# Forward pass of a two-layer graph transformer with mixture-of-experts feed-forward

A Trainium2 kernel in raw Bass, and a series of changes to it. Each change is traced through the code, then its result is given.

The kernel keeps 625 nodes of 512 features on chip, as five row tiles of 125 nodes or as four feature blocks of 128, and takes them through graph aggregation, attention and expert feed-forward layers. Each engine runs its own program, and hand-placed semaphores order them. The tensor engine takes the eight PSUM banks in rotation through `claim`, which waits until the tile eight places earlier has been read, and `psum_full` counts the finished tiles. The last stage is a run-time loop over the active experts: banks 5 to 7 hold hidden blocks, which the scalar engine turns into `hb` with Silu, and banks 0 to 4 accumulate the output, which the vector engine adds to `x`. Expert weights arrive in four chunks that are reloaded for the next expert as they are consumed.

## The inputs

The reference program's inputs, by name, type and shape:

~~~text
x: float32 [625, 512]
src: int32 [10000]
dst: int32 [10000]
edge_type_2: int32 [10000]
L0_gnn_basis1: float32 [30, 512, 512]
L0_gnn_att1: float32 [2, 30]
L0_gnn_gate_w1: float32 [2, 512, 1]
L0_gnn_root1: float32 [512, 512]
L0_gnn_bias1: float32 [512]
L0_gnn_basis2: float32 [30, 512, 512]
L0_gnn_att2: float32 [2, 30]
L0_gnn_gate_w2: float32 [2, 512, 1]
L0_gnn_root2: float32 [512, 512]
L0_gnn_bias2: float32 [512]
L0_mix_kqv_w: float32 [512, 1536]
L0_mix_kqv_b: float32 [1536]
L0_mix_proj_w: float32 [512, 512]
L0_mix_proj_b: float32 [512]
L0_mix_n1_g: float32 [512]
L0_mix_n1_b: float32 [512]
L0_mix_n2_g: float32 [512]
L0_mix_n2_b: float32 [512]
L0_mix_mlp_w1: float32 [512, 512]
L0_mix_mlp_b1: float32 [512]
L0_mix_mlp_w2: float32 [512, 512]
L0_mix_mlp_b2: float32 [512]
L0_mix_w: float32 [256, 512]
L0_ffn_router_w: float32 [64, 512]
L0_ffn_w1: float32 [128, 512]
L0_ffn_b1: float32 [128]
L0_ffn_w2: float32 [512, 128]
L0_ffn_b2: float32 [512]
L1_gnn_norm1_g: float32 [512]
L1_gnn_norm1_b: float32 [512]
L1_gnn_norm2_g: float32 [512]
L1_gnn_norm2_b: float32 [512]
L1_gnn_W_conv: float32 [512, 512]
L1_gnn_b_conv: float32 [512]
L1_gnn_Wq: float32 [512, 512]
L1_gnn_Wk: float32 [512, 512]
L1_gnn_Wv: float32 [512, 512]
L1_gnn_Wo: float32 [512, 512]
L1_gnn_proj: float32 [256, 64]
L1_mix_w_qkv: float32 [1536, 512]
L1_mix_w_proj: float32 [512, 512]
L1_mix_b_proj: float32 [512]
L1_ffn_Wg: float32 [512, 8]
L1_ffn_bg: float32 [8]
L1_ffn_W1: float32 [8, 512, 2048]
L1_ffn_b1: float32 [8, 2048]
L1_ffn_W2: float32 [8, 2048, 512]
L1_ffn_b2: float32 [8, 512]
~~~

## The kernel

This version passes the check below. Parts that the changes do not touch are left out, as marked.

~~~python
import concourse.bass as bass
from concourse import mybir
from contextlib import ExitStack
N = 625
H = 512
NE = 10000
P = 125
TT = N // P
KT = H // 128
ET = NE // P
EP = ET // 2
NB = 30
M = 256
E0 = 64
CAP = 512
F0 = 128
E1, F1 = 8, 2048
HEADS, DH = 8, 64
NA = 128
HALF = ((0, 312), (312, 313))
ROW = TT * H
COLW = 626
SLOT = 2624
COLS = [("n1_g", 4), ("n1_b", 4), ("kq_b", 8), ("n2_g", 4), ("n2_b", 4), ("mlp_b1", 4), ("bias1", 4),
        ("ffn_b1", 1), ("b_conv", 4), ("g1", 4), ("b1n", 4), ("g2", 4), ("b2n", 4), ("b_proj", 4)]
COL_AT, _at = {}, 0
for _n, _c in COLS:
    COL_AT[_n] = _at
    _at += _c
NCOLS = _at
ROWS = {"v_b": 0, "proj_b": 1, "mlp_b2": 2, "bias2": 3, "ffn_b2": 4}
PSUM_ORDER = [("xnT", 5), ("hT", 5), ("rng", 1), ("A", 20),
              ("kq", 16), ("v", 5), ("wk", 3), ("xdk", 1), ("wq", 3), ("xdq", 1),
              ("qpT", 5), ("kptv", 2), ("ks", 1), ("D", 1), ("yT", 8), ("proj", 5), ("h2T", 5), ("m1", 8), ("m2", 5),
              ("gate1", 1), ("Z1", 16), ("h1T", 8), ("gate2", 1), ("h1r", 5), ("Z2", 16), ("o2", 5),
              ("xfT", 5), ("rt", 1), ("hf", 2), ("pos", 1), ("fy", 5),
              ("AnT", 7), ("xn2T", 5), ("xbr", 5), ("agg", 8), ("conv", 8),
              ("aq", 1), ("ak", 1), ("av", 1), ("ad", 1), ("uk", 4), ("uq", 4), ("kv", 3), ("qfT", 4),
              ("at", 2), ("atT", 1), ("ha", 1),
              ("xq", 8), ("xk", 5), ("xv", 5), ("xkv", 1), ("xo", 8), ("xp", 8), ("x3r", 5),
              ("xeT", 5), ("el", 1), ("en", 1), ("combT", 2), ("eb2", 5)]
TILE0, _at = {}, 0
for _n, _c in PSUM_ORDER:
    TILE0[_n] = _at
    _at += _c
NTILES = dict(PSUM_ORDER)
def gps_two_layers(nc, I, out):
    f32, f16, i32 = mybir.dt.float32, mybir.dt.float16, mybir.dt.int32
    ALU, ACT, AX = mybir.AluOpType, mybir.ActivationFunctionType, mybir.AxisListType
    ctx = ExitStack()
    with ctx:
        def sb(name, shape, dt=f32):
            return ctx.enter_context(nc.sbuf_tensor(name, shape, dt))
        sems = {}
        def S(name):
            if name not in sems:
                sems[name] = ctx.enter_context(nc.semaphore(name))
            return sems[name]
        slot = [sb(f"slot{i}", [128, SLOT]) for i in range(8)]
        weights = sb("weights", [128, 20736])
        AT = sb("AT", [P, 2, TT, N])
        bank = [ctx.enter_context(nc.psum_tensor(f"bank{i}", [128, 512], f32)) for i in range(8)]
# ... lines 63 to 76 left out
        edges = sb("edges", [P, 3, ET], i32)
        small = sb("small", [128, 1024])
        rng_i = sb("rng_i", [1, 16], i32)
        el_i = sb("el_i", [1, 16], i32)
        def row(s):
            return slot[s][0:P, 0:ROW].rearrange("p (j n) -> p j n", j=TT)
        def col(s):
            return slot[s][:, 0:KT * COLW].rearrange("p (k t) -> p k t", k=KT)
        def wmat(at, k=KT, n=H):
            return weights[:, at:at + k * n].rearrange("p (k n) -> p k n", k=k)
        def rowvec(name):
            return slot[7][0:P, ROWS[name] * H:(ROWS[name] + 1) * H]
        def colvec(name, k):
            return cols[:, COL_AT[name] + k:COL_AT[name] + k + 1]
# ... lines 91 to 142 left out
        qp = slot[4][0:P, TT * M:2 * TT * M].rearrange("p (j m) -> p j m", j=TT)
        qpT = slot[6][:, 0:2 * COLW].rearrange("p (c t) -> p c t", c=2)
        kptvT = slot[6][:, 1252:1252 + 1024].rearrange("p (c n) -> p c n", c=2)
        xdk, xdq, ksum, rD = small[0:P, 960:965], small[0:P, 965:970], small[:, 970:972], small[0:P, 972:977]
        hfT = slot[3][:, 0:N]
        HEAD_ORDER = [0, 2, 1, 3, 4, 6, 5, 7]
        def ub(stage, h):
            at = HEAD_ORDER.index(h)
            return B(stage, at // 2)[:, M * (at % 2):M * (at % 2) + M]
        def table(s, i, e):
            return slot[s][0:P, TT * e * i:TT * e * (i + 1)].rearrange("p (j e) -> p j e", j=TT)
        rtp, eexp = table(6, 1, E0), small[0:P, 40:45]
        iota_e = sb("iota_e", [128, E0])
        def B(stage, n=0):
            return bank[(TILE0[stage] + n) % 8]
        freed = {}
        for name, count in PSUM_ORDER:
            for n in range(count):
                freed[TILE0[name] + n] = (name, n + 1)
        for n in range(4):
            freed[TILE0["uk"] + n] = ("uk", 2 * n + 2)
            freed[TILE0["uq"] + n] = ("uq", 2 * n + 2)
        for n in range(3):
            freed[TILE0["wk"] + n] = ("wk", min(2 * n + 2, TT))
            freed[TILE0["wq"] + n] = ("wq", min(2 * n + 2, TT))
        def filled(stage, count):
            return TILE0[stage] + count
        def claim(pe, stage, n=0):
            g = TILE0[stage] + n
            if g >= 8:
                name, value = freed[g - 8]
                pe.wait_ge(S(name + "_out"), value)
            return B(stage, n)
        block = ctx.enter_context(nc.Block())
        @block.sync
        def _(sp):
            def load(dst, src, name):
                sp.dma_start(dst, src).then_inc(S(name), 16)
            load(x, I["x"].rearrange("(j p) n -> p j n", p=P), "x_in")
            load(edges[:, :, :], I["edges"], "edges_in")
            load(att[:, :, :, :], I["att"].partition_broadcast(128), "att_in")
            for l in range(2):
                b = I[f"L0_gnn_basis{l + 1}"].rearrange("b (k p) n -> b p k n", p=128)
                done = S(f"w{l}_sum")
                for u in range(2):
                    if l == 1:
                        sp.wait_ge(S("w0_sum"), 4 * 14 + 2 * u + 2)
                    load(basis[u], b[u], f"basis_in{u}")
                with sp.Fori(1, NB // 2) as p:
                    for u in range(2):
                        sp.wait_ge(done, 4 * p + (2 * u - 2))
                        sp.dma_start(basis[u], b[bass.ds(2 * p + u, 1)].rearrange("o p k n -> (o p) k n")).then_inc(S(f"basis_in{u}"), 16)
            sp.wait_ge(S("w1_sum"), 4 * 15)
            load(Wq, I["L1_gnn_Wq"].rearrange("(k p) n -> p k n", p=128), "Wqkvo_in")
            load(Wk, I["L1_gnn_Wk"].rearrange("(k p) n -> p k n", p=128), "Wqkvo_in")
            sp.wait_ge(S("psum_full"), filled("h1T", 8))
            load(Wv, I["L1_gnn_Wv"].rearrange("(k p) n -> p k n", p=128), "Wqkvo_in")
            load(Wo, I["L1_gnn_Wo"].rearrange("(k p) n -> p k n", p=128), "Wqkvo_in")
            sp.wait_ge(S("psum_full"), filled("o2", 5))
            load(W_conv, I["L1_gnn_W_conv"].rearrange("(k p) n -> p k n", p=128), "Wconv_in")
            load(projT[0:64, :], I["projT"], "projT_in")
            load(projT[64:128, :], I["projT"], "projT_in")
            load(w_qkv, I["w_qkvT"].rearrange("(k p) n -> p k n", p=128), "wqkv_in")
            load(w_proj2, I["w_projT"].rearrange("(k p) n -> p k n", p=128), "wproj_in")
            load(Wg, I["L1_ffn_Wg"].rearrange("(k p) n -> p k n", p=128), "Wg_in")
            load(small[0:P, 0:E1], I["L1_ffn_bg"].partition_broadcast(P), "Wg_in")
            load(eb1[:, :], I["eb1"], "eb_in")
            sp.wait_ge(S("psum_full"), filled("ha", 1))
            load(eb2, I["L1_ffn_b2"], "eb_in")
            sp.wait_ge(S("elist"), 1)
            sp.wait_ge(S("psum_full"), filled("xp", 8))
            n_act = sp.value_load(el_i[0:1, 8:9], min_val=2, max_val=E1)
            w1v = I["L1_ffn_W1"].rearrange("e (k p) f -> e p k f", p=128)
            w2v = I["L1_ffn_W2"].rearrange("e (f p) n -> e p f n", p=128)
            def load_chunk(e, c):
                sp.dma_start(ew1[c], w1v[bass.ds(e, 1), :, :, 512 * c:512 * c + 512].rearrange("o p k f -> (o p) k f")).then_inc(S(f"ew_in{c}"), 16)
                sp.dma_start(ew2[c], w2v[bass.ds(e, 1), :, 4 * c:4 * c + 4, :].rearrange("o p f n -> (o p) f n")).then_inc(S(f"ew_in{c}"), 16)
            e = sp.value_load(el_i[0:1, 0:1], min_val=0, max_val=E1 - 1)
            for c in range(4):
                load_chunk(e, c)
            with sp.Fori(0, n_act - 1) as it:
                e = sp.value_load(el_i[0:1, bass.ds(it + 1, 1)], min_val=0, max_val=E1 - 1)
                for c in range(4):
                    sp.wait_ge(S("y_mm"), 16 * it + 4 * c + 5)
                    load_chunk(e, c)
            sp.wait_ge(S("result"), 1)
            sp.dma_start(out.rearrange("(j p) n -> p j n", p=P), x).then_inc(S("stored"), 16)
            sp.wait_ge(S("stored"), 16)
        @block.gpsimd
        def _(pool):
            step = [0]
            def link(ins):
                step[0] += 1
                ins.then_inc(S("pool_step"), 1)
                pool.wait_ge(S("pool_step"), step[0])
            link(pool.memset(ident[:, :], 0.0))
            link(pool.memset(ones[:, :], 1.0))
            link(pool.memset(zero[:, :], 0.0))
            link(pool.memset(halfsum[:, :], 0.5))
            link(pool.memset(eps[:, 0:1], 1e-5))
            link(pool.memset(eps[:, 1:2], 1e-3))
            link(pool.memset(eps[:, 2:3], -0.5))
            link(pool.affine_select(out=ident[:, :], in_=ident[:, :], compare_op=ALU.not_equal, fill=1.0,
                                    base=0, pattern=[[-1, 128]], channel_multiplier=1))
            link(pool.affine_select(out=tri[:, :], in_=ones[0:P, 0:P], compare_op=ALU.is_gt, fill=0.0,
                                    base=0, pattern=[[1, P]], channel_multiplier=-1))
            link(pool.affine_select(out=halfsum[:, 0:1], in_=halfsum[:, 0:1], compare_op=ALU.is_ge, fill=0.0,
                                    base=63, pattern=[[0, 1]], channel_multiplier=-1))
            link(pool.affine_select(out=halfsum[:, 1:2], in_=halfsum[:, 1:2], compare_op=ALU.is_ge, fill=0.0,
                                    base=-64, pattern=[[0, 1]], channel_multiplier=1))
            link(pool.iota(iota_src, pattern=[[1, N]], base=0, channel_multiplier=0, allow_small_or_imprecise_dtypes=True))
            link(pool.iota(iota_e[:, :], pattern=[[1, E0]], base=0, channel_multiplier=0, allow_small_or_imprecise_dtypes=True))
            pool.iota(iota_dst, pattern=[[1024, 2], [1, P]], base=0, channel_multiplier=0,
                      allow_small_or_imprecise_dtypes=True).then_inc(S("consts"), 1)
            pool.wait_ge(S("rows_in"), 16 * len(ROWS))
            for j in range(TT):
                pool.wait_ge(S("v_out"), j + 1)
                pool.tensor_tensor(row(3)[:, j, :], row(3)[:, j, :], rowvec("v_b"), ALU.add).then_inc(S("vrow"), 1)
            pool.wait_ge(S("vrow"), 5)
            pool.wait_ge(S("psum_full"), filled("kptv", 2))
            for j in range(TT):
                pool.tensor_tensor(row(3)[:, j, :], row(3)[:, j, :], rowvec("proj_b"), ALU.add).then_inc(S("vb"), 1)
            for j in range(TT):
                pool.wait_ge(S("proj_out"), j + 1)
                pool.wait_ge(S("vb"), j + 1)
                pool.tensor_tensor(row(4)[:, j, :], row(4)[:, j, :], row(3)[:, j, :], ALU.add).then_inc(S("y_row"), 1)
            link(pool.tensor_tensor(rowvec("mlp_b2"), rowvec("mlp_b2"), rowvec("bias2"), ALU.add))
            pool.wait_ge(S("xn_row"), 5)
            for j in range(TT):
                link(pool.tensor_tensor(x[:, j, :], x[:, j, :], rowvec("mlp_b2"), ALU.add))
            pool.wait_ge(S("y_row"), 5)
            for j in range(TT):
                pool.tensor_tensor(x[:, j, :], x[:, j, :], row(4)[:, j, :], ALU.add).then_inc(S("x_y"), 1)
            for j in range(TT):
                pool.wait_ge(S("m2_out"), j + 1)
                pool.wait_ge(S("x_y"), j + 1)
                pool.tensor_tensor(x[:, j, :], x[:, j, :], row(5)[:, j, :], ALU.add).then_inc(S("x_mix"), 1)
            pool.wait_ge(S("psum_full"), filled("Z2", 16))
            pool.tensor_tensor(AT0, AT0, AT1, ALU.add).then_inc(S("A_sum"), 1)
            pool.wait_ge(S("ak_out"), 1)
            pool.tensor_tensor(sq_ak, akT, akT, ALU.mult).then_inc(S("a_sq"), 1)
            pool.wait_ge(S("aq_out"), 1)
            pool.tensor_tensor(sq_aq, aqT, aqT, ALU.mult).then_inc(S("a_sq"), 1)
            pool.wait_ge(S("kmax"), 1)
            pool.partition_all_reduce(amax_kr, amax_k, 128, bass.bass_isa.ReduceOp.max).then_inc(S("kmax_all"), 1)
        @block.scalar
        def _(act):
            def load(dst, src, name):
                act.dma_start(dst, src).then_inc(S(name), 16)
            step = [0]
            def link(ins):
                step[0] += 1
                ins.then_inc(S("act_step"), 1)
                act.wait_ge(S("act_step"), step[0])
            def sqrt_for(n, e):
                act.wait_ge(S("ln_var"), n + 1)
                act.activation(sd[:, :] if e == 2 else sd[0:P, :], mv[0:P, :, 1:2].rearrange("p j o -> p (j o)"), ACT.Sqrt,
                               bias=eps[0:P, e:e + 1]).then_inc(S("ln_std"), 1)
            def copy_out(stage, n, dst, src, func=ACT.Copy, **kw):
                act.wait_ge(S("psum_full"), filled(stage, n + 1))
                act.activation(dst, src, func, **kw).then_inc(S(stage + "_out"), 1)
            def transposed(stage, dst):
                for j in range(TT):
                    copy_out(stage, j, dst[:, :, P * j:P * j + P], B(stage, j)[:, 0:KT * P].rearrange("p (k t) -> p k t", k=KT))
# ... lines 307 to 320 left out
            for j in range(TT):
                act.wait_ge(S("psum_full"), filled("hT", j + 1))
                for k in range(KT):
                    ins = act.activation(col(4)[:, k, P * j:P * j + P], B("hT", j)[:, P * k:P * k + P], ACT.Identity,
# ... lines 325 to 340 left out
            def exps(w, xd, dst, xdv):
                copy_out(xd, 0, xdv, B(xd)[0:P, 0:TT])
                act.wait_ge(S(xd + "_out"), 1)
                for j in range(TT):
                    act.wait_ge(S("psum_full"), filled(w, j // 2 + 1))
                    act.activation(dst[:, j, :], B(w, j // 2)[0:P, M * (j % 2):M * (j % 2) + M], ACT.Exp,
                                   bias=xdv[:, j:j + 1]).then_inc(S(w + "_out"), 1)
            exps("wk", "xdk", kp, xdk)
            act.wait_ge(S("sqk"), 1)
# ... lines 350 to 365 left out
            for j in range(TT):
                act.wait_ge(S("psum_full"), filled("h2T", j + 1))
                for k in range(KT):
                    ins = act.activation(col(5)[:, k, P * j:P * j + P], B("h2T", j)[:, P * k:P * k + P], ACT.Identity,
# ... lines 370 to 379 left out
            act.wait_ge(S("y_row"), 5)
            act.wait_ge(S("psum_full"), filled("h2T", 5))
            act.wait_ge(S("x_y"), 5)
            for j in range(TT):
                for r in range(2):
                    act.activation(row(3 + r)[:, j, :], xn[:, j, :], ACT.Copy, scale=gates[:, 0, j, r:r + 1]).then_inc(S("xg1"), 1)
            act.wait_ge(S("x_mix"), 5)
            for l, (Z, last) in enumerate((("Z1", "h1T"), ("Z2", "o2"))):
                if l == 1:
# ... lines 389 to 393 left out
                    for j in range(TT):
                        act.wait_ge(S("psum_full"), filled("h1r", j + 1))
                        for r in range(2):
                            ins = act.activation(row(3 + r)[:, j, :], B("h1r", j)[0:P, :], ACT.Copy, scale=gates[:, 1, j, r:r + 1])
# ... lines 398 to 413 left out
            act.wait_ge(S("bn_var"), 1)
            act.activation(sd[:, 0:KT], mv[:, 0:KT, 1:2].rearrange("p j o -> p (j o)"), ACT.Sqrt, bias=eps[:, 0:1]).then_inc(S("bn_std"), 1)
            for k in range(KT):
                act.wait_ge(S("bn1"), k + 1)
                act.activation(col(3)[:, k, 0:N], col(3)[:, k, 0:N], ACT.Identity, bias=colvec("b1n", k)).then_inc(S("xbT"), 1)
            for j in range(TT):
                copy_out("xbr", j, row(4)[:, j, :], B("xbr", j)[0:P, :])
# ... lines 421 to 426 left out
            SC = float(DH) ** -0.25
# ... lines 428 to 432 left out
            for h in HEAD_ORDER:
                act.activation(ke[:, h, :], ub("uk", h), ACT.Exp, bias=abias_k[:, h:h + 1]).then_inc(S("uk_out"), 1)
            act.wait_ge(S("qbias"), 1)
            for h in HEAD_ORDER:
                act.activation(qe[:, h, :], ub("uq", h), ACT.Exp, bias=abias_q[:, h:h + 1]).then_inc(S("uq_out"), 1)
            for n in range(3):
                w = min(6, 16 - 6 * n)
                copy_out("kv", n, kv_sb[:, 6 * n:6 * n + w, :], B("kv", n)[:, 0:65 * w].rearrange("p (g d) -> p g d", g=w))
            for n in range(4):
                copy_out("qfT", n, qfT[:, 2 * n:2 * n + 2, :, :], B("qfT", n)[:, :].rearrange("p (h c t) -> p h c t", h=2, c=2))
            copy_out("atT", 0, attnT, B("atT")[:, :].rearrange("p (k t) -> p k t", k=KT))
            copy_out("ha", 0, haT, B("ha")[:, :].rearrange("p (k t) -> p k t", k=KT))
            for n in range(8 + TT):
                act.wait_ge(S("xmin"), n + 1)
                w = HALF[n % 2][1] if n < 8 else H
                t = tmp[:, n % 2, 0:w] if n < 8 else tmp[0:P, n % 2, 0:w]
                act.activation(t, t, ACT.Exp).then_inc(S("xexp"), 1)
            for j in range(TT):
                copy_out("xv", j, row(5)[:, j, :], B("xv", j)[0:P, :])
            for n in range(8):
                m, (a, w) = n // 2, HALF[n % 2]
                copy_out("xo", n, col(1)[:, m, a:a + w], B("xo", n)[:, 0:w])
            act.wait_ge(S("bn_var"), 2)
            act.activation(sd[:, 0:KT], mv[:, 0:KT, 1:2].rearrange("p j o -> p (j o)"), ACT.Sqrt, bias=eps[:, 0:1]).then_inc(S("bn_std"), 1)
            sqrt_for(5, 0)
            transposed("xeT", col(2))
            act.wait_ge(S("el_sub"), 1)
            act.activation(eexp, eexp, ACT.Exp).then_inc(S("el_exp"), 1)
            act.wait_ge(S("elist"), 1)
            act.wait_ge(S("eb_in"), 32)
            for n in range(2):
                w = (500, 125)[n]
                copy_out("combT", n, combT[:, 500 * n:500 * n + w], B("combT", n)[0:E1, 0:w])
            n_act = act.value_load(el_i[0:1, 8:9], min_val=2, max_val=E1)
            with act.Fori(0, n_act) as it:
                e = act.value_load(el_i[0:1, bass.ds(it, 1)], min_val=0, max_val=E1 - 1)
                act.wait_ge(S("eh_out"), 32 * it + 1)
                act.wait_ge(S("eb_in"), 32)
                act.activation(eb1_now[:, :], eb1[:, bass.ds(16 * e, 16)], ACT.Copy).then_inc(S("eb1_now"), 1)
                act.wait_ge(S("eb1_now"), it + 1)
                for f in range(16):
                    if f < 4:
                        act.wait_ge(S("y_mm"), 16 * it + 1)
                    else:
                        act.wait_ge(S("y_mm"), 16 * it + f - 2)
                    for hf in range(2):
                        a, w = HALF[hf]
                        n = 2 * f + hf
                        act.wait_ge(S("eh_mm"), 32 * it + n + 1)
                        act.activation(hb[:, f % 4, a:a + w], bank[5 + n % 3][:, 0:w], ACT.Silu,
                                       bias=eb1_now[:, f:f + 1]).then_inc(S("eh_out"), 1)
        @block.vector
        def _(dve):
            step = [0]
            def link(ins):
                step[0] += 1
                ins.then_inc(S("dve_step"), 1)
                dve.wait_ge(S("dve_step"), step[0])
            norms = [0]
            def layernorm(src, dst, name, wait=None):
# ... lines 493 to 507 left out
            def batchnorm(src, dst, gain, name):
                for k in range(KT):
                    for hf, (a, w) in enumerate(HALF):
                        ins = dve.bn_stats(tmp[:, 0, 12 * k + 6 * hf:12 * k + 6 * hf + 6], src[:, k, a:a + w])
                link(ins)
                for k in range(KT):
# ... lines 514 to 522 left out
            def bc(v, e):
                return v.unsqueeze(2).to_broadcast([P, TT, e])
            def iota_bc(e):
                return iota_e[0:P, 0:e].unsqueeze(1).to_broadcast([P, TT, e])
            def top_two(val, e, tables, best, low):
                eq, hot = tables[0], tables[1:3]
                idx = small[0:P, 20:25]
                for i in range(2):
                    link(dve.tensor_reduce(best[i], val, AX.X, ALU.max))
                    link(dve.tensor_tensor(eq, val, bc(best[i], e), ALU.is_equal))
                    link(dve.scalar_tensor_tensor(eq, eq, -float(e), iota_bc(e), ALU.mult, ALU.add))
                    link(dve.tensor_reduce(idx, eq, AX.X, ALU.min))
                    link(dve.tensor_tensor(hot[i], eq, bc(idx, e), ALU.is_equal))
                    if i == 0:
                        link(dve.scalar_tensor_tensor(tables[3], hot[0], -low, val, ALU.mult, ALU.add))
                        val = tables[3]
# ... lines 539 to 624 left out
            T = [table(6, i, E0) for i in range(8)]
# ... lines 626 to 663 left out
            for n in range(4):
                dve.wait_ge(S("psum_full"), filled("uk", n + 1))
                h = HEAD_ORDER[2 * n]
                ins = dve.tensor_reduce(amax_k[:, h:h + 3:2], B("uk", n)[:, :].rearrange("p (h m) -> p h m", h=2), AX.X, ALU.max)
# ... lines 668 to 671 left out
            for n in range(4):
                dve.wait_ge(S("psum_full"), filled("uq", n + 1))
                h = HEAD_ORDER[2 * n]
                ins = dve.tensor_reduce(amax_q[:, h:h + 3:2], B("uq", n)[:, :].rearrange("p (h m) -> p h m", h=2), AX.X, ALU.max)
            link(ins)
            dve.scalar_tensor_tensor(abias_q, adiag[:, 0:8], -1.0, amax_q, ALU.mult, ALU.subtract).then_inc(S("qbias"), 1)
# ... lines 678 to 696 left out
            dve.memset(kvb, 0.0).then_inc(S("kvb_zero"), 1)
            def phi_tile(n):
                if n < 8:
                    a, w = HALF[n % 2]
                    return B("xq", n)[:, 0:w], tmp[:, n % 2, 0:w], col(3)[:, n // 2, a:a + w]
                return B("xk", n - 8)[0:P, :], tmp[0:P, n % 2, :], row(4)[:, n - 8, :]
            def phi_min(n):
                name, at = ("xq", n) if n < 8 else ("xk", n - 8)
                dve.wait_ge(S("psum_full"), filled(name, at + 1))
                if n >= 2:
                    dve.wait_ge(S("xq_out" if n - 2 < 8 else "xk_out"), n - 1 if n - 2 < 8 else n - 9)
                src, t, _ = phi_tile(n)
                dve.tensor_scalar(t, src, 0.0, None, ALU.min).then_inc(S("xmin"), 1)
            phi_min(0)
            for n in range(8 + TT):
                if n + 1 < 8 + TT:
                    phi_min(n + 1)
                dve.wait_ge(S("xexp"), n + 1)
                src, t, dst = phi_tile(n)
                dve.scalar_tensor_tensor(dst, src, 0.0, t, ALU.max, ALU.add).then_inc(S("xq_out" if n < 8 else "xk_out"), 1)
            dve.wait_ge(S("psum_full"), filled("xkv", 1))
            dve.wait_ge(S("kvb_zero"), 1)
            kvp = B("xkv")[:, :].rearrange("p (k e) -> p k e", k=KT)
            SCALE = float(DH) ** -0.5
            dve.tensor_scalar(kvb[0:64, :, 0:64], kvp[0:64, :, 0:64], SCALE, None, ALU.mult)
            dve.tensor_scalar(kvb[64:128, :, 64:128], kvp[64:128, :, 64:128], SCALE, None, ALU.mult).then_inc(S("xkv_out"), 1)
            bsum = small[:, 990:994]
            link(dve.tensor_tensor(bsum, cols[:, COL_AT["b_proj"]:COL_AT["b_proj"] + KT], cols[:, COL_AT["b2n"]:COL_AT["b2n"] + KT], ALU.add))
            batchnorm(col(6), col(6), "g2", "bn2")
# ... lines 726 to 735 left out
            U = [table(6, i, E1) for i in range(6)]
            dve.wait_ge(S("psum_full"), filled("el", 1))
            dve.wait_ge(S("Wg_in"), 32)
            dve.tensor_tensor(U[0], B("el")[0:P, 0:TT * E1].rearrange("p (j e) -> p j e", j=TT),
                              small[0:P, 0:E1].unsqueeze(1).to_broadcast([P, TT, E1]), ALU.add).then_inc(S("el_out"), 1)
            dve.wait_ge(S("el_out"), 1)
            top_two(U[0], E1, [U[1], U[2], U[3], U[4]], [b1, b2], 1e30)
            link(dve.tensor_tensor(U[4], U[2], U[3], ALU.add))
            sel = U[5].rearrange("p j e -> p (j e)")[:, 0:E1]
            dve.tensor_reduce(sel, U[4].rearrange("p j e -> p e j"), AX.X, ALU.add).then_inc(S("selected"), 1)
            dve.tensor_tensor(eexp, b2, b1, ALU.subtract).then_inc(S("el_sub"), 1)
            dve.wait_ge(S("el_exp"), 1)
            link(dve.tensor_scalar(s1, eexp, 1.0, None, ALU.add))
            link(dve.reciprocal(s1, s1))
            link(dve.tensor_tensor(b2, s1, eexp, ALU.mult))
            link(dve.tensor_tensor(U[2], U[2], bc(s1, E1), ALU.mult))
            link(dve.tensor_tensor(U[3], U[3], bc(b2, E1), ALU.mult))
            dve.tensor_tensor(comb, U[2], U[3], ALU.add).then_inc(S("comb"), 1)
            for i, name in enumerate(("y_mm", "eh_out", "x4")):
                dve.memset(small[0:1, 1020 + i:1021 + i], 0.0).then_inc(S(name), 1)
            dve.wait_ge(S("psum_full"), filled("en", 1))
            act1, key1, srt = small[0:1, 800:808], small[0:1, 808:816], small[0:1, 816:824]
            dve.tensor_scalar(act1, B("en")[0:1, 0:E1], 0.5, None, ALU.is_ge).then_inc(S("en_out"), 1)
            dve.wait_ge(S("en_out"), 1)
            link(dve.scalar_tensor_tensor(key1, iota_e[0:1, 0:E1], -float(E1), act1, ALU.add, ALU.mult))
            link(dve.tensor_scalar(key1, key1, -1.0, None, ALU.mult))
            link(dve.max(srt, key1))
            link(dve.tensor_scalar(srt, srt, -1.0, float(E1), ALU.mult, ALU.add))
            link(dve.tensor_scalar(srt, srt, float(E1 - 1), None, ALU.min))
            link(dve.tensor_copy(el_i[0:1, 0:8], srt))
            link(dve.tensor_reduce(key1[:, 0:1], act1, AX.X, ALU.add))
            dve.tensor_copy(el_i[0:1, 8:9], key1[:, 0:1]).then_inc(S("elist"), 1)
            dve.wait_ge(S("elist"), 1)
            for j in range(TT):
                dve.wait_ge(S("psum_full"), filled("eb2", j + 1))
                dve.tensor_tensor(x[:, j, :], B("eb2", j)[0:P, :], x[:, j, :], ALU.add).then_inc(S("eb2_out"), 1)
            dve.wait_ge(S("eb2_out"), 5)
            n_act = dve.value_load(el_i[0:1, 8:9], min_val=2, max_val=E1)
            with dve.Fori(0, n_act) as it:
                e = dve.value_load(el_i[0:1, bass.ds(it, 1)], min_val=0, max_val=E1 - 1)
                dve.wait_ge(S("y_mm"), 16 * it + 17)
                dve.wait_ge(S("x4"), TT * it + 1)
                for j in range(TT):
                    dve.scalar_tensor_tensor(x[:, j, :], bank[j][0:P, :], comb[:, j, bass.ds(e, 1)], x[:, j, :],
                                             ALU.mult, ALU.add).then_inc(S("x4"), 1)
            dve.wait_ge(S("x4"), TT * n_act + 1)
            dve.memset(small[0:1, 1019:1020], 0.0).then_inc(S("result"), 1)
        @block.tensor
        def _(pe):
            def group(out, pairs):
                for i, (a, b) in enumerate(pairs):
                    ins = pe.matmul(out, a, b, start=i == 0, stop=i == len(pairs) - 1)
                return ins
            def to_cols(stage, src, ready, n=TT, free=P):
                for j in range(n):
                    bk = claim(pe, stage, j)
                    pe.wait_ge(S(ready), j + 1)
                    for k in range(KT):
                        ins = pe.transpose(bk[:, P * k:P * k + P], src[:, j, 128 * k:128 * k + 128], ident[0:P, 0:P])
                    ins.then_inc(S("psum_full"), 1)
            def to_rows(stage, src):
                for j in range(TT):
                    bk = claim(pe, stage, j)
                    for k in range(KT):
                        ins = pe.transpose(bk[0:P, 128 * k:128 * k + 128], src[:, k, P * j:P * j + P], ident[:, :])
                    ins.then_inc(S("psum_full"), 1)
            def cols_out(stage, w, at, act_in, tiles=KT, n0=0, k_in=KT):
                for m in range(tiles):
                    for hf, (a, wd) in enumerate(HALF):
                        n = n0 + 2 * m + hf
                        bk = claim(pe, stage, n)
                        group(bk[:, 0:wd], [(w[:, k, at + 128 * m:at + 128 * m + 128], act_in[:, k, a:a + wd])
                                            for k in range(k_in)]).then_inc(S("psum_full"), 1)
            def rows_out(stage, act_in, w, at=0, k_in=KT, width=H):
                for j in range(TT):
                    bk = claim(pe, stage, j)
                    group(bk[0:P, 0:width], [(act_in[:, k, P * j:P * j + P], w[:, k, at:at + width])
                                             for k in range(k_in)]).then_inc(S("psum_full"), 1)
            def small_rows(stage, act_in, w, width):
                bk = claim(pe, stage)
                for j in range(TT):
                    ins = group(bk[0:P, width * j:width * j + width], [(act_in[:, k, P * j:P * j + P], w[:, k, :]) for k in range(KT)])
                ins.then_inc(S("psum_full"), 1)
# ... lines 819 to 846 left out
            def features(w, xd, srcT, squares, ready):
                for j in range(TT):
                    if j % 2 == 0:
                        bk = claim(pe, w, j // 2)
                    ins = group(bk[0:P, M * (j % 2):M * (j % 2) + M], [(srcT[:, k, P * j:P * j + P], prm_w[:, k, :]) for k in range(KT)])
                    if j % 2 == 1 or j == TT - 1:
                        ins.then_inc(S("psum_full"), 1)
                bk = claim(pe, xd)
                pe.wait_ge(S(ready), 1)
                for j in range(TT):
                    ins = group(bk[0:P, j:j + 1], [(squares[:, k, P * j:P * j + P], eps[:, 2:3]) for k in range(KT)])
                ins.then_inc(S("psum_full"), 1)
# ... lines 859 to 895 left out
            def neighbours(stage):
                for n in range(16):
                    r, m, (a, w) = n // 8, n // 2 % 4, HALF[n % 2]
                    bk = claim(pe, stage, n)
                    group(bk[:, 0:w], [(row(3 + r)[:, j, 128 * m:128 * m + 128], AT[:, r, j, a:a + w]) for j in range(TT)])\
                        .then_inc(S("psum_full"), 1)
# ... lines 902 to 1023 left out
            bk = claim(pe, "xkv")
            pe.wait_ge(S("xk_out"), 5)
            pe.wait_ge(S("xv_out"), 5)
            for p in range(KT):
                ins = group(bk[:, 128 * p:128 * p + 128], [(row(4)[:, j, 128 * p:128 * p + 128], row(5)[:, j, 128 * p:128 * p + 128]) for j in range(TT)])
            ins.then_inc(S("psum_full"), 1)
            pe.wait_ge(S("xkv_out"), 1)
            pe.wait_ge(S("xq_out"), 8)
            for n in range(8):
                m, (a, w) = n // 2, HALF[n % 2]
                bk = claim(pe, "xo", n)
                group(bk[:, 0:w], [(kvb[:, m, :], col(3)[:, m, a:a + w])]).then_inc(S("psum_full"), 1)
            pe.wait_ge(S("xo_out"), 8)
# ... lines 1037 to 1039 left out
            to_rows("x3r", col(6))
            to_cols("xeT", row(1), "xe_row")
            pe.wait_ge(S("xeT_out"), 5)
            pe.wait_ge(S("Wg_in"), 32)
# ... lines 1044 to 1048 left out
            for n in range(2):
                bk = claim(pe, "combT", n)
                for j in ((0, 1, 2, 3), (4,))[n]:
                    ins = pe.transpose(bk[0:E1, P * (j % 4):P * (j % 4) + P], comb[:, j, :], ident[0:P, 0:P])
                ins.then_inc(S("psum_full"), 1)
            pe.wait_ge(S("combT_out"), 2)
            pe.wait_ge(S("eb_in"), 32)
            for j in range(TT):
                bk = claim(pe, "eb2", j)
                group(bk[0:P, :], [(combT[:, P * j:P * j + P], eb2)]).then_inc(S("psum_full"), 1)
            pe.wait_ge(S("eb2_out"), 5)
            pe.wait_ge(S("elist"), 1)
            n_act = pe.value_load(el_i[0:1, 8:9], min_val=2, max_val=E1)
            with pe.Fori(0, n_act) as it:
                def output(f):
                    pe.wait_ge(S("eh_out"), 32 * it + 2 * f + 3)
                    for j in range(TT):
                        ins = pe.matmul(bank[j][0:P, :], hb[:, f % 4, P * j:P * j + P], ew2[f // 4][:, f % 4, :],
                                        start=f == 0, stop=f == 15)
                    ins.then_inc(S("y_mm"), 1)
                for f in range(16):
                    if f % 4 == 0:
                        pe.wait_ge(S(f"ew_in{f // 4}"), 32 * it + 32)
                    for hf, (a, w) in enumerate(HALF):
                        n = 2 * f + hf
                        pe.wait_ge(S("eh_out"), 32 * it + max(n - 2, 0) + 1)
                        group(bank[5 + n % 3][:, 0:w], [(ew1[f // 4][:, k, 128 * (f % 4):128 * (f % 4) + 128], col(2)[:, k, a:a + w])
                                                        for k in range(KT)]).then_inc(S("eh_mm"), 1)
                    if f == 1:
                        pe.wait_ge(S("x4"), TT * it + 1)
                    if f:
                        output(f - 1)
                output(15)
_COLS = {"n1_g": "L0_mix_n1_g", "n1_b": "L0_mix_n1_b", "n2_g": "L0_mix_n2_g", "n2_b": "L0_mix_n2_b", "mlp_b1": "L0_mix_mlp_b1",
         "bias1": "L0_gnn_bias1", "ffn_b1": "L0_ffn_b1", "b_conv": "L1_gnn_b_conv", "g1": "L1_gnn_norm1_g", "b1n": "L1_gnn_norm1_b",
         "g2": "L1_gnn_norm2_g", "b2n": "L1_gnn_norm2_b", "b_proj": "L1_mix_b_proj"}
_PLAIN = ["x", "L0_gnn_basis1", "L0_gnn_basis2", "L0_gnn_root1", "L0_gnn_root2", "L0_mix_kqv_w",
          "L0_mix_proj_w", "L0_mix_mlp_w1", "L0_mix_mlp_w2", "L1_gnn_Wq", "L1_gnn_Wk", "L1_gnn_Wv", "L1_gnn_Wo", "L1_gnn_W_conv",
          "L1_ffn_Wg", "L1_ffn_bg", "L1_ffn_W1", "L1_ffn_W2", "L1_ffn_b2"]
def kernel(**inputs):
# ... lines 1089 to 1092 left out
    g = {k: _np.asarray(v) for k, v in inputs.items()}
    laid = {name: g[name] for name in _PLAIN}
    by_feature = dict({n: g[src] for n, src in _COLS.items()}, kq_b=g["L0_mix_kqv_b"][:2 * H])
    laid["cols"] = _np.concatenate([by_feature[n].reshape(-1, 128).T for n, _ in COLS], axis=1)
    laid["edges"] = _np.stack([g["src"], g["dst"], g["edge_type_2"]]).reshape(3, ET, P).transpose(2, 0, 1)
    laid["att"] = _np.stack([g["L0_gnn_att1"], g["L0_gnn_att2"]])
    laid["gate_w"] = _np.stack([g[f"L0_gnn_gate_w{l}"][:, :, 0].reshape(2, KT, 128).transpose(2, 1, 0) for l in (1, 2)], axis=1)
    laid["prm_wT"] = g["L0_mix_w"].T
    laid["router_wT"] = g["L0_ffn_router_w"].T
    laid["ffn_w1T"] = g["L0_ffn_w1"].T
    laid["ffn_w2T"] = g["L0_ffn_w2"].T
    laid["projT"] = g["L1_gnn_proj"].T
    laid["w_qkvT"] = g["L1_mix_w_qkv"].T
    laid["w_projT"] = g["L1_mix_w_proj"].T
    laid["eb1"] = g["L1_ffn_b1"].reshape(E1, F1 // 128, 128).transpose(2, 0, 1).reshape(128, E1 * F1 // 128)
    for name, src in (("v_b", g["L0_mix_kqv_b"][2 * H:]), ("proj_b", g["L0_mix_proj_b"]), ("mlp_b2", g["L0_mix_mlp_b2"]),
                      ("bias2", g["L0_gnn_bias2"]), ("ffn_b2", g["L0_ffn_b2"])):
        laid["row_" + name] = src
    nc = _bacc.Bacc("TRN2", target_bir_lowering=False, num_devices=1)
    arrays, aps = {}, {}
    for name, a in laid.items():
        arrays["in_" + name] = _np.ascontiguousarray(a)
        aps[name] = nc.dram_tensor("in_" + name, a.shape, _mybir.dt.from_np(a.dtype), kind="ExternalInput").ap()
    out = nc.dram_tensor("out_0", (N, H), _mybir.dt.float32, kind="ExternalOutput").ap()
# ... lines 1117 to 1120 left out
~~~

## The check

Each version is built for the chip and then run in the instruction-level simulator with its race detector on. The run must end, and the outputs must be finite and agree with the reference within bounds. A version can fail by a data race (a PSUM bank conflict among them), a semaphore race, a deadlock, NaN or inf, wrong values, a read of memory that it has not written, or a refusal by the build. The simulator fills memory that was never written with NaN and refuses most reads of bytes that still belong to an earlier tile.

## Change 1, to the kernel above

~~~diff
--- before.py
+++ after.py
@@ -223,7 +223,7 @@
             with sp.Fori(0, n_act - 1) as it:
                 e = sp.value_load(el_i[0:1, bass.ds(it + 1, 1)], min_val=0, max_val=E1 - 1)
                 for c in range(4):
-                    sp.wait_ge(S("y_mm"), 16 * it + 4 * c + 5)
+                    sp.wait_ge(S("y_mm"), 16 * it + 4 * c + 4)
                     load_chunk(e, c)
             sp.wait_ge(S("result"), 1)
             sp.dma_start(out.rearrange("(j p) n -> p j n", p=P), x).then_inc(S("stored"), 16)
@@ -466,21 +466,21 @@
             n_act = act.value_load(el_i[0:1, 8:9], min_val=2, max_val=E1)
             with act.Fori(0, n_act) as it:
                 e = act.value_load(el_i[0:1, bass.ds(it, 1)], min_val=0, max_val=E1 - 1)
-                act.wait_ge(S("eh_out"), 32 * it + 1)
+                act.wait_ge(S("eh_out"), 32 * it)
                 act.wait_ge(S("eb_in"), 32)
                 act.activation(eb1_now[:, :], eb1[:, bass.ds(16 * e, 16)], ACT.Copy).then_inc(S("eb1_now"), 1)
                 act.wait_ge(S("eb1_now"), it + 1)
                 for f in range(16):
                     if f < 4:
-                        act.wait_ge(S("y_mm"), 16 * it + 1)
+                        act.wait_ge(S("y_mm"), 16 * it)
                     else:
-                        act.wait_ge(S("y_mm"), 16 * it + f - 2)
+                        act.wait_ge(S("y_mm"), 16 * it + f - 3)
                     for hf in range(2):
                         a, w = HALF[hf]
                         n = 2 * f + hf
                         act.wait_ge(S("eh_mm"), 32 * it + n + 1)
                         act.activation(hb[:, f % 4, a:a + w], bank[5 + n % 3][:, 0:w], ACT.Silu,
-                                       bias=eb1_now[:, f:f + 1]).then_inc(S("eh_out"), 1)
+                                       bias=eb1[:, bass.ds(16 * e + f, 1)]).then_inc(S("eh_out"), 1)
         @block.vector
         def _(dve):
             step = [0]
@@ -751,8 +751,6 @@
             link(dve.tensor_tensor(U[2], U[2], bc(s1, E1), ALU.mult))
             link(dve.tensor_tensor(U[3], U[3], bc(b2, E1), ALU.mult))
             dve.tensor_tensor(comb, U[2], U[3], ALU.add).then_inc(S("comb"), 1)
-            for i, name in enumerate(("y_mm", "eh_out", "x4")):
-                dve.memset(small[0:1, 1020 + i:1021 + i], 0.0).then_inc(S(name), 1)
             dve.wait_ge(S("psum_full"), filled("en", 1))
             act1, key1, srt = small[0:1, 800:808], small[0:1, 808:816], small[0:1, 816:824]
             dve.tensor_scalar(act1, B("en")[0:1, 0:E1], 0.5, None, ALU.is_ge).then_inc(S("en_out"), 1)
@@ -773,13 +771,13 @@
             n_act = dve.value_load(el_i[0:1, 8:9], min_val=2, max_val=E1)
             with dve.Fori(0, n_act) as it:
                 e = dve.value_load(el_i[0:1, bass.ds(it, 1)], min_val=0, max_val=E1 - 1)
-                dve.wait_ge(S("y_mm"), 16 * it + 17)
-                dve.wait_ge(S("x4"), TT * it + 1)
+                dve.wait_ge(S("y_mm"), 16 * it + 16)
+                dve.wait_ge(S("x4"), TT * it)
                 for j in range(TT):
                     dve.scalar_tensor_tensor(x[:, j, :], bank[j][0:P, :], comb[:, j, bass.ds(e, 1)], x[:, j, :],
                                              ALU.mult, ALU.add).then_inc(S("x4"), 1)
-            dve.wait_ge(S("x4"), TT * n_act + 1)
-            dve.memset(small[0:1, 1019:1020], 0.0).then_inc(S("result"), 1)
+            dve.wait_ge(S("x4"), TT * n_act)
+            dve.memset(small[0:1, 1021:1022], 0.0).then_inc(S("result"), 1)
         @block.tensor
         def _(pe):
             def group(out, pairs):
@@ -1061,7 +1059,7 @@
             n_act = pe.value_load(el_i[0:1, 8:9], min_val=2, max_val=E1)
             with pe.Fori(0, n_act) as it:
                 def output(f):
-                    pe.wait_ge(S("eh_out"), 32 * it + 2 * f + 3)
+                    pe.wait_ge(S("eh_out"), 32 * it + 2 * f + 2)
                     for j in range(TT):
                         ins = pe.matmul(bank[j][0:P, :], hb[:, f % 4, P * j:P * j + P], ew2[f // 4][:, f % 4, :],
                                         start=f == 0, stop=f == 15)
@@ -1071,11 +1069,11 @@
                         pe.wait_ge(S(f"ew_in{f // 4}"), 32 * it + 32)
                     for hf, (a, w) in enumerate(HALF):
                         n = 2 * f + hf
-                        pe.wait_ge(S("eh_out"), 32 * it + max(n - 2, 0) + 1)
+                        pe.wait_ge(S("eh_out"), 32 * it + max(n - 2, 0))
                         group(bank[5 + n % 3][:, 0:w], [(ew1[f // 4][:, k, 128 * (f % 4):128 * (f % 4) + 128], col(2)[:, k, a:a + w])
                                                         for k in range(KT)]).then_inc(S("eh_mm"), 1)
                     if f == 1:
-                        pe.wait_ge(S("x4"), TT * it + 1)
+                        pe.wait_ge(S("x4"), TT * it)
                     if f:
                         output(f - 1)
                 output(15)
~~~

The change drops the initial increments of y_mm, eh_out and x4, lowers by one the waits that counted them, moves the result memset's target, and takes the Silu bias from eb1 at a run-time offset. Two things are to be checked: whether every lowered wait still covers the access it guards, and whether eb1[:, bass.ds(16 * e + f, 1)] is the loaded bias column of expert e and block f.

Counting from zero, each expert gives 16 increments of `y_mm`, 32 of `eh_out` and TT = 5 of `x4`. `output(f)` waits for `32 * it + 2 * f + 2`, both Silu halves of block f. Matmul n waits for 32 * it + n - 2 Silus, so Silu n - 3 has read bank 5 + n % 3; below n = 3 the previous expert's 32 are done. A Silu with f below 4 waits for 16 * it, all of the previous expert's outputs, and one with f of 4 or more waits for `16 * it + f - 3`, the count after `output(f - 4)` read its slot. Chunk c reloads after `output(4c + 3)`, and the TensorE page of the Trainium skill has matmuls complete in program order. `TT * it` covers banks 0 to 4, and the vector engine's 16 * it + 16 is the count after this expert's `output(15)`. For the first expert, `elist`, `combT_out` 2 and `eb2_out` 5 already cover the last readers of all eight banks. Every lowered wait covers its access.

The host puts b1[e, 128f + p] at row p, column 16e + f. `eb_in` at 32 covers both loads on it, eb1 and eb2, and `bass.ds(16 * e + f, 1)` selects that column. The bias is correct.

Verdict: it passes the check.

Result: the version passed the check.

## Change 2, on top of change 1

~~~diff
--- before.py
+++ after.py
@@ -480,7 +480,7 @@
                         n = 2 * f + hf
                         act.wait_ge(S("eh_mm"), 32 * it + n + 1)
                         act.activation(hb[:, f % 4, a:a + w], bank[5 + n % 3][:, 0:w], ACT.Silu,
-                                       bias=eb1[:, bass.ds(16 * e + f, 1)]).then_inc(S("eh_out"), 1)
+                                       bias=eb1_now[:, f:f + 1]).then_inc(S("eh_out"), 1)
         @block.vector
         def _(dve):
             step = [0]
@@ -1102,7 +1102,7 @@
     laid["projT"] = g["L1_gnn_proj"].T
     laid["w_qkvT"] = g["L1_mix_w_qkv"].T
     laid["w_projT"] = g["L1_mix_w_proj"].T
-    laid["eb1"] = g["L1_ffn_b1"].reshape(E1, F1 // 128, 128).transpose(2, 0, 1).reshape(128, E1 * F1 // 128)
+    laid["eb1"] = g["L1_ffn_b1"].reshape(E1, F1 // 128, 128).transpose(0, 2, 1)
     for name, src in (("v_b", g["L0_mix_kqv_b"][2 * H:]), ("proj_b", g["L0_mix_proj_b"]), ("mlp_b2", g["L0_mix_mlp_b2"]),
                       ("bias2", g["L0_gnn_bias2"]), ("ffn_b2", g["L0_ffn_b2"])):
         laid["row_" + name] = src
~~~

The change takes the Silu bias from eb1_now again and lays the host array eb1 out as expert, feature within block, block. Two things are to be checked: whether the load of I["eb1"] into eb1[:, :] puts expert e's bias for block f in column 16 * e + f, and whether the copy into eb1_now is ordered after the previous expert's Silu reads and before its own.

`transpose(0, 2, 1)` turns the (8, 16, 128) array into (8, 128, 16), with b1[e, 128f + q] at flat index 2048e + 16q + f. The load `load(eb1[:, :], I["eb1"], "eb_in")` fills 128 rows of 128 columns, the same 16384 elements in order. Row p, column c therefore receives flat index 128p + c, which is expert p // 16, feature q = 8 * (p % 16) + c // 16, block c % 16.

Column 16e + f at row p should hold expert e and q = p. Row 16 of column 0 instead holds expert 1's feature 0, where expert 0's feature 16 belongs. Only row 0 for expert 0 and row 127 for expert 7 come out in place.

Each expert makes 32 Silus, so `act.wait_ge(S("eh_out"), 32 * it)` puts the copy after the previous expert's reads, and `eb1_now` at it + 1 puts it before its own. The ordering holds, but it delivers wrong biases: nearly every hidden unit passes Silu with another unit's bias, and the sums in `x` are wrong.

Verdict: it gives wrong values.

Result: the version gave wrong values.

~~~text
output 0 (625, 512): relative error 4.499e-02 (under 2e-2 is asked for); farthest at (32, 403): -1491.521484375 for -1061.5322265625
~~~

## Change 3, on top of change 1

~~~diff
--- before.py
+++ after.py
@@ -466,10 +466,6 @@
             n_act = act.value_load(el_i[0:1, 8:9], min_val=2, max_val=E1)
             with act.Fori(0, n_act) as it:
                 e = act.value_load(el_i[0:1, bass.ds(it, 1)], min_val=0, max_val=E1 - 1)
-                act.wait_ge(S("eh_out"), 32 * it)
-                act.wait_ge(S("eb_in"), 32)
-                act.activation(eb1_now[:, :], eb1[:, bass.ds(16 * e, 16)], ACT.Copy).then_inc(S("eb1_now"), 1)
-                act.wait_ge(S("eb1_now"), it + 1)
                 for f in range(16):
                     if f < 4:
                         act.wait_ge(S("y_mm"), 16 * it)
@@ -480,7 +476,7 @@
                         n = 2 * f + hf
                         act.wait_ge(S("eh_mm"), 32 * it + n + 1)
                         act.activation(hb[:, f % 4, a:a + w], bank[5 + n % 3][:, 0:w], ACT.Silu,
-                                       bias=eb1[:, bass.ds(16 * e + f, 1)]).then_inc(S("eh_out"), 1)
+                                       bias=eb1_now[:, f:f + 1]).then_inc(S("eh_out"), 1)
         @block.vector
         def _(dve):
             step = [0]
~~~

The change removes the per-expert copy into eb1_now with its waits, and takes the Silu bias from eb1_now. Two things are to be checked: whether the remaining waits in the scalar loop order each Silu against the matmuls that use its PSUM bank and its hb slot, and whether eb1_now[:, f:f + 1] holds expert e's loaded bias whenever a Silu reads it.

Silu n waits for `eh_mm` at 32 * it + n + 1, so its hidden matmul group has filled bank 5 + n % 3. The tensor engine refills that bank only after `eh_out` shows Silu n finished. For `hb`, blocks 0 to 3 wait for `y_mm` at 16 * it, all of the previous expert's outputs, and later blocks wait for 16 * it + f - 3, the count after `output(f - 4)` read the same slot f % 4. None of these waits was deleted, so banks and slots stay ordered.

The loaded bias goes to another buffer: `load(eb1[:, :], I["eb1"], "eb_in")` fills eb1. In the version it starts from, the line `act.activation(eb1_now[:, :], eb1[:, bass.ds(16 * e, 16)], ACT.Copy)` carried expert e's 16 columns into eb1_now, and this diff deletes it. The first Silu, at it = 0 and f = 0, then takes `eb1_now[:, 0:1]` as its bias with nothing having been put there. It reads memory that the kernel has not written.

Verdict: it reads memory that it has not written, or goes out of bounds.

Result: the version read memory that it had not written, or went out of bounds.

~~~text
RuntimeError: Attempt to read data for sbuf tensor eb1_now (id: 35) accessed memory that's uninitialized
~~~

## Change 4, on top of change 1

~~~diff
--- before.py
+++ after.py
@@ -480,7 +480,7 @@
                         n = 2 * f + hf
                         act.wait_ge(S("eh_mm"), 32 * it + n + 1)
                         act.activation(hb[:, f % 4, a:a + w], bank[5 + n % 3][:, 0:w], ACT.Silu,
-                                       bias=eb1[:, bass.ds(16 * e + f, 1)]).then_inc(S("eh_out"), 1)
+                                       bias=eb1_now[:, f:f + 1]).then_inc(S("eh_out"), 1)
         @block.vector
         def _(dve):
             step = [0]
@@ -703,8 +703,6 @@
             def phi_min(n):
                 name, at = ("xq", n) if n < 8 else ("xk", n - 8)
                 dve.wait_ge(S("psum_full"), filled(name, at + 1))
-                if n >= 2:
-                    dve.wait_ge(S("xq_out" if n - 2 < 8 else "xk_out"), n - 1 if n - 2 < 8 else n - 9)
                 src, t, _ = phi_tile(n)
                 dve.tensor_scalar(t, src, 0.0, None, ALU.min).then_inc(S("xmin"), 1)
             phi_min(0)
@@ -1102,7 +1100,7 @@
     laid["projT"] = g["L1_gnn_proj"].T
     laid["w_qkvT"] = g["L1_mix_w_qkv"].T
     laid["w_projT"] = g["L1_mix_w_proj"].T
-    laid["eb1"] = g["L1_ffn_b1"].reshape(E1, F1 // 128, 128).transpose(2, 0, 1).reshape(128, E1 * F1 // 128)
+    laid["eb1"] = g["L1_ffn_b1"].reshape(E1, F1 // 128, 128).transpose(0, 2, 1)
     for name, src in (("v_b", g["L0_mix_kqv_b"][2 * H:]), ("proj_b", g["L0_mix_proj_b"]), ("mlp_b2", g["L0_mix_mlp_b2"]),
                       ("bias2", g["L0_gnn_bias2"]), ("ffn_b2", g["L0_ffn_b2"])):
         laid["row_" + name] = src
~~~

The change takes the Silu bias from eb1_now, lays the host array eb1 out expert first, and removes phi_min's wait on xq_out or xk_out. Two things are to be checked: whether phi_min's write to a tmp half is ordered after the read of that half two tiles earlier, and whether the load of I["eb1"] puts expert e's block f bias in column 16 * e + f of eb1.

`phi_min(n)` writes `tmp[:, n % 2, 0:w]`, and the `scalar_tensor_tensor` of tile n reads that half. The vector queue runs phi_min(0), phi_min(1), a wait for `xexp` 1, the combine of tile 0, then phi_min(2), which writes half 0 again. Its one remaining wait is `psum_full` at filled("xq", 3), and xq tile 2 takes the bank of the tile eight places earlier, a qfT tile, so that wait depends on no xq combine. The `xexp` wait reaches back through `xmin` to phi_min(0) only.

Tile 0's combine signals its end on `xq_out`, and phi_min(2) no longer waits for it. Issue order on the vector queue is no proof that the earlier instruction is complete: the VectorE page of the Trainium skill calls the DRAIN a start-to-start gap, not a data-visibility fence. The write to half 0 races with the combine's read.

The expert-first eb1 is a second fault. Flat order puts expert p // 16 into row p, so column 16e + f mixes experts. The expert loop reads it long after phi_min(2), so the race is met first.

Verdict: it fails with a data race.

Result: the version failed with a data race.

~~~text
RaceCondition: Single-core race (core 0)
WRITE(tmp) without proper synchronization with prior op READ(tmp) which is DVE instruction #500, but this WRITE is only synchronized with DVE instructions through #498.
Prior Instruction I-2078 : DVE TensorScalarPtr wait:S[xexp]>=1 out=[dt.float32@slot3_set:[[2624, 128], [1, 312]]] in=[dt.float32@bank6_set:[[512, 128], [1, 312]], 0, dt.float32@tmp_set:[[1024, 128], [1, 312]]] op0=AluOpType.max reverse0=False op1=AluOpType.add reverse1=False apply_transpose=False is_tensor_scalar_addr=False is_scalar_tensor_tensor=True is_tensor_tensor_scan=False negate_second_output=False  update:S[xq_out]++1
[cut]
~~~

## Change 5, on top of change 1

~~~diff
--- before.py
+++ after.py
@@ -480,7 +480,7 @@
                         n = 2 * f + hf
                         act.wait_ge(S("eh_mm"), 32 * it + n + 1)
                         act.activation(hb[:, f % 4, a:a + w], bank[5 + n % 3][:, 0:w], ACT.Silu,
-                                       bias=eb1[:, bass.ds(16 * e + f, 1)]).then_inc(S("eh_out"), 1)
+                                       bias=eb1_now[:, f:f + 1]).then_inc(S("eh_out"), 1)
         @block.vector
         def _(dve):
             step = [0]
~~~

The change takes the bias of each expert's Silu from eb1_now, the per-expert copy, in place of eb1 at a run-time offset. Two things are to be checked: whether the wait for eh_out at 32 * it keeps the copy from overwriting eb1_now before the previous expert's Silu reads finish, and whether the wait for eb1_now at it + 1 covers this expert's copy before its first Silu.

Each pass of the scalar loop issues 16 blocks of two halves, and each Silu raises `eh_out` once on completion, so an expert adds 32. At pass it the copy waits for `eh_out` at 32 * it, reached only when every Silu of the earlier passes has finished reading its `eb1_now` column. At it = 0 there is no earlier reader. The copy's source is ready as well: `eb_in` at 32 is the full count of the two loads on it, eb1 and eb2. The overwrite cannot overtake a read.

The copy raises `eb1_now` once per pass, so the count reaches it + 1 only when this pass's copy is complete. `act.wait_ge(S("eb1_now"), it + 1)` stands ahead of the block loop, so all 32 Silus start after it. The copy takes columns 16e to 16e + 15, hence `eb1_now[:, f:f + 1]` is column 16e + f, where the host laid b1[e, 128f + p] in row p. Every Silu reads its own expert's bias.

Verdict: it passes the check.

Result: the version passed the check.
